# A change to a kernel

A Trainium2 kernel in Tile. Each change is traced through the code before it is run; then its result is given, and at the end why.

## The inputs

From the reference program:

~~~python
kernel_name = 'mk_vit_tower_d1_tok_img256_e98e00'
~~~

The reference program's inputs, by name, type and shape:

~~~text
x: float32 [4, 64, 512, 64]
L0_tok_W: float32 [256, 1152]
L0_attn_Wq: float32 [256, 256]
L0_attn_bq: float32 [256]
L0_attn_Wk: float32 [256, 256]
L0_attn_bk: float32 [256]
L0_attn_Wv: float32 [256, 256]
L0_attn_bv: float32 [256]
L0_attn_decay: float32 [256]
L0_attn_ln1_g: float32 [256]
L0_attn_ln1_b: float32 [256]
L0_attn_W1: float32 [1024, 256]
L0_attn_b1: float32 [1024]
L0_attn_W2: float32 [256, 1024]
L0_attn_b2: float32 [256]
L0_attn_ln2_g: float32 [256]
L0_attn_ln2_b: float32 [256]
L0_ffn_router_w: float32 [8, 256]
L0_ffn_w1: float32 [8, 256, 256]
L0_ffn_b1: float32 [8, 256]
L0_ffn_w2: float32 [8, 256, 256]
L0_ffn_b2: float32 [8, 256]
~~~

## The kernel

This version passes the check below.

~~~python
from contextlib import ExitStack
from itertools import zip_longest
import numpy as np
import concourse.bass as bass
import concourse.tile as tile
from concourse import mybir
from concourse.bass import ts
from concourse.masks import make_identity
from concourse._compat import with_exitstack
F32 = mybir.dt.float32
I32 = mybir.dt.int32
AF = mybir.ActivationFunctionType
ALU = mybir.AluOpType
AX = mybir.AxisListType
P = 128
PATCH, STRIDE = 16, 8
NF = PATCH // 2 + 1
EPS = 1e-5
TERMS = list(range(NF)) + [NF + f for f in range(1, NF - 1)]
BQ, BK, BV, DEC, G1, B1, G2, B2, MB1, EB1 = 0, 2, 4, 6, 8, 10, 12, 14, 16, 24
@with_exitstack
def vit_tower_kernel(
    ctx: ExitStack,
    tc: tile.TileContext,
    x: bass.AP,
    coef: bass.AP,
    wtok: bass.AP,
    wqkv: bass.AP,
    vecs: bass.AP,
    w1: bass.AP,
    w2: bass.AP,
    mb2: bass.AP,
    rw: bass.AP,
    wex: bass.AP,
    route_c: bass.AP,
    out: bass.AP,
):
    nc = tc.nc
    B, NBLK, _, XW = x.shape
    D = wtok.shape[1]
    C = P // 2
    H = w1.shape[1]
    E = rw.shape[1]
    KD, KH = D // P, H // P
    J = STRIDE // 2
    TT = 4
    BLK = TT * P
    U = TT // 2
    NV = 8
    NE = XW // (J * NV) // 2 + 1
    NO = NE - 1
    NT = len(TERMS)
    S = 2 * P
    NW = wex.shape[1]
    NB = B * NBLK
    NTOK = NB * BLK
    RW = D + 4
    FIRST, DIFF, SECOND, NUMBER = D, D + 1, D + 2, D + 3
    PERB = 2 * BLK // S
    FULL = [max(0, PERB * n - (E - 1)) for n in range(NB)]
    FULL.append(PERB * NB + E - 1)
    REG = NTOK + S
    SPARE = E - 1
    ROWS = E * REG + SPARE * S
    KMAX = FULL[NB] - FULL[NB - 1]
    const = ctx.enter_context(tc.tile_pool(name="const", bufs=1))
    xpool = ctx.enter_context(tc.tile_pool(name="xp", bufs=2))
    def load_x(i):
        xb = xpool.tile([P, XW], F32, name="xb")
        nc.sync.dma_start(out=xb, in_=x[i // NBLK, i % NBLK])
        return xb
    weff = const.tile([P, 2 * J, D], F32)
    wsum = const.tile([P, J, D], F32)
    with tc.tile_pool(name="prep", bufs=1) as prep:
        cf = prep.tile([P, 8, NT], F32)
        nc.sync.dma_start(out=cf, in_=coef)
        wf = prep.tile([P, NT, D], F32)
        wv = wtok.rearrange("(r c) d -> c r d", c=C)
        for h in range(2):
            rows = slice(h * C, (h + 1) * C)
            nc.sync.dma_start(out=wf[rows, 0:NF, :], in_=wv[:, 0:NF, :])
            nc.sync.dma_start(out=wf[rows, NF:NT, :], in_=wv[:, NF + 1 : 2 * NF - 1, :])
        xs = {0: load_x(0)}
        eo = prep.tile([P, 2, J, D], F32)
        freq = list(range(NF)) + list(range(1, NF - 1))
        for odd in range(2):
            terms = [r for r in range(NT) if freq[r] % 2 == odd]
            for j in range(J):
                eng = nc.vector
                for r in terms:
                    if r == terms[0]:
                        eng.tensor_scalar(eo[:, odd, j, :], wf[:, r, :], cf[:, j, r : r + 1], None, ALU.mult)
                    else:
                        eng.scalar_tensor_tensor(
                            eo[:, odd, j, :], wf[:, r, :], cf[:, j, r : r + 1], eo[:, odd, j, :], ALU.mult, ALU.add
                        )
            if odd == 0:
                nc.scalar.mul(wsum, eo[:, 0], 2.0)
        nc.vector.tensor_tensor(weff[:, 0:J, :], eo[:, 0], eo[:, 1], ALU.add)
        nc.vector.tensor_tensor(weff[:, J:, :], eo[:, 0], eo[:, 1], ALU.subtract)
    vec = const.tile([P, vecs.shape[1]], F32)
    nc.sync.dma_start(out=vec, in_=vecs)
    wqkv_sb = const.tile([P, 3, KD, D], F32)
    nc.sync.dma_start(out=wqkv_sb, in_=wqkv.rearrange("w (k p) d -> p w k d", p=P))
    w1_sb = const.tile([P, KD, H], F32)
    nc.sync.dma_start(out=w1_sb, in_=w1.rearrange("(k p) h -> p k h", p=P))
    w2_sb = const.tile([P, KH, D], F32)
    nc.sync.dma_start(out=w2_sb, in_=w2.rearrange("(k p) d -> p k d", p=P))
    rw_sb = const.tile([P, KD, E], F32)
    nc.sync.dma_start(out=rw_sb, in_=rw.rearrange("(k p) e -> p k e", p=P))
    mb2_sb = const.tile([P, D], F32)
    nc.sync.dma_start(out=mb2_sb, in_=mb2.partition_broadcast(P))
    rc = const.tile([P, 2, P], F32)
    nc.sync.dma_start(out=rc, in_=route_c)
    ident = const.tile([P, P], F32)
    make_identity(nc, ident)
    mhalf = const.tile([P, 2, TT], F32)
    nc.gpsimd.memset(mhalf, -0.5)
    key0 = const.tile([P, TT, E], F32)
    for e in range(E):
        nc.gpsimd.memset(key0[:, :, e : e + 1], float(E - e))
    tile_f = const.tile([1, KMAX], F32)
    nc.gpsimd.iota(tile_f, pattern=[[1, KMAX]], base=0, channel_multiplier=0, allow_small_or_imprecise_dtypes=True)
    ones_e = const.tile([1, E], F32)
    nc.gpsimd.memset(ones_e, 1.0)
    euler = const.tile([P, TT], F32)
    nc.gpsimd.memset(euler, float(np.e))
    first = const.tile([P, E + 1], F32)
    for e in range(E + 1):
        nc.gpsimd.memset(first[:, e : e + 1], float(e * REG))
    cnt = const.tile([P, E], F32)
    nc.gpsimd.tensor_copy(cnt, first[:, :E])
    taken = const.tile([1, E], F32)
    nc.gpsimd.memset(taken, 0.0)
    none = const.tile([P, 2, RW], F32)
    nc.gpsimd.memset(none, 0.0)
    nc.gpsimd.iota(
        none[:, :, NUMBER : NUMBER + 1].bitcast(I32), pattern=[[1, 2]], base=NTOK, channel_multiplier=2
    )
    dram = ctx.enter_context(tc.tile_pool(name="dram", bufs=1, space=bass.MemoryType.DRAM))
    one = ctx.enter_context(tc.tile_pool(name="one", bufs=1))
    two = ctx.enter_context(tc.tile_pool(name="two", bufs=2))
    three = ctx.enter_context(tc.tile_pool(name="three", bufs=3))
    four = ctx.enter_context(tc.tile_pool(name="four", bufs=4))
    six = ctx.enter_context(tc.tile_pool(name="six", bufs=6))
    five = ctx.enter_context(tc.tile_pool(name="five", bufs=5))
    small = ctx.enter_context(tc.tile_pool(name="small", bufs=2))
    p_mm = ctx.enter_context(tc.tile_pool(name="p_mm", bufs=4, space=bass.MemoryType.PSUM))
    p_tm = ctx.enter_context(tc.tile_pool(name="p_tm", bufs=3, space=bass.MemoryType.PSUM))
    p_sm = ctx.enter_context(tc.tile_pool(name="p_sm", bufs=1, space=bass.MemoryType.PSUM))
    class Norm:
        def __init__(self):
            self.st = small.tile([P, TT, 6], F32, name="st")
            self.mv = small.tile([P, TT, 2], F32, name="mv")
        def stats(self, src, t):
            nc.vector.bn_stats(self.st[:, t, :], src[:, t, :])
            nc.vector.bn_aggr(self.mv[:, t, :], self.st[:, t, :])
        def factors(self, twice=False):
            n = 2 if twice else 1
            self.rstd = small.tile([P, n, TT], F32, name=f"rstd{n}")
            nc.gpsimd.tensor_scalar(self.rstd[:, 0, :], self.mv[:, :, 1], EPS, None, ALU.add)
            if twice:
                nc.gpsimd.tensor_scalar(
                    self.rstd[:, 1, :], self.mv[:, :, 1], 1.0 + EPS, EPS * EPS, ALU.mult, ALU.add
                )
            nc.gpsimd.tensor_tensor(self.rstd, self.rstd, mhalf[:, 0:n, :], ALU.pow)
        def apply(self, dst, src, i=0):
            for t in range(TT):
                nc.vector.tensor_scalar(
                    dst[:, t, :D],
                    src[:, t, :],
                    self.mv[:, t, 0:1],
                    self.rstd[:, i, t : t + 1],
                    ALU.subtract,
                    ALU.mult,
                )
    def to_features(dst, src, g=None, b=None, scan=False):
        for k in range(KD):
            ps = p_mm.tile([P, BLK], F32, name="mm")
            for t in range(TT):
                nc.tensor.transpose(ps[:, ts(t, P)], src[:, t, ts(k, P)], ident)
            if g is None:
                nc.scalar.copy(dst[:, k, :], ps)
            else:
                into = dst[:, k, :]
                if scan:
                    into = into.rearrange("p (u q r) -> p u r q", u=U, r=2)
                    ps = ps.rearrange("p (u r q) -> p u r q", u=U, r=2)
                nc.scalar.activation(
                    into, ps, AF.Identity, bias=vec[:, b + k : b + k + 1], scale=vec[:, g + k : g + k + 1]
                )
    def feature_mm(w, rhs, m):
        ps = p_mm.tile([P, BLK], F32, name="mm")
        for k in range(KD):
            nc.tensor.matmul(ps, lhsT=w[:, k, ts(m, P)], rhs=rhs[:, k, :], start=k == 0, stop=k == KD - 1)
        return ps
    carry = const.tile([P, KD], F32)
    class Block:
        def __init__(self, i):
            self.i = i
        def differences(self, xb):
            self.xb = xb
            ev = xb[:, : J * NV * NE].rearrange("p (j v n) -> p j v n", j=J, v=NV)
            od = xb[:, J * NV * NE :].rearrange("p (j v n) -> p j v n", j=J, v=NV)
            self.xd = one.tile([P, 2, J, NV, NO], F32, name="xd")
            nc.vector.tensor_tensor(self.xd[:, 0], ev[:, :, :, :NO], od, ALU.subtract)
            nc.vector.tensor_tensor(self.xd[:, 1], ev[:, :, :, 1:], od, ALU.subtract)
        def embed(self):
            od = self.xb[:, J * NV * NE :].rearrange("p (j w) -> p j w", j=J)
            xd = self.xd.rearrange("p i j v n -> p i j (v n)")
            self.h = three.tile([P, TT, D], F32, name="h")
            ps = p_tm.tile([P, U, D], F32, name="tm")
            for u in range(U):
                for j in range(J):
                    nc.tensor.matmul(
                        ps[:, u, :], lhsT=od[:, j, ts(u, P)], rhs=wsum[:, j, :], start=j == 0, stop=j == J - 1
                    )
            ms = one.tile([P, U, D], F32, name="ms")
            nc.scalar.copy(ms, ps)
            norm = Norm()
            for u in range(U):
                yield
                ps = p_tm.tile([P, 2, D], F32, name="tm")
                for i in range(2):
                    for j in range(J):
                        nc.tensor.matmul(
                            ps[:, i, :],
                            lhsT=xd[:, i, j, ts(u, P)],
                            rhs=weff[:, i * J + j, :],
                            start=j == 0,
                            stop=j == J - 1,
                        )
                nc.vector.tensor_tensor(
                    self.h[:, ts(u, 2), :], ps, ms[:, u : u + 1, :].to_broadcast([P, 2, D]), ALU.add
                )
                for i in range(2):
                    norm.stats(self.h, 2 * u + i)
            norm.factors(twice=True)
            self.z = one.tile([P, TT, D], F32, name="z")
            self.zz = one.tile([P, TT, D], F32, name="zz")
            norm.apply(self.zz, self.h, 1)
            norm.apply(self.z, self.h, 0)
        def features1(self):
            self.hT = two.tile([P, KD, BLK], F32, name="hT")
            to_features(self.hT, self.zz, G1, B1, scan=True)
        def retention(self, m):
            if m == 0:
                self.kv = one.tile([P, KD, BLK], F32, name="kv")
                self.ret = one.tile([P, KD, BLK], F32, name="ret")
            ks = two.tile([P, BLK], F32, name="ks")
            at = slice(m, m + 1)
            pk = feature_mm(wqkv_sb[:, 1], self.hT, m)
            nc.scalar.activation(ks, pk, AF.Identity, bias=vec[:, BK + m : BK + m + 1])
            pv = feature_mm(wqkv_sb[:, 2], self.hT, m)
            nc.vector.scalar_tensor_tensor(
                self.kv[:, m, :], pv, vec[:, BV + m : BV + m + 1], ks, ALU.add, ALU.mult
            )
            nc.vector.tensor_tensor_scan(
                ks,
                vec[:, DEC + m : DEC + m + 1].to_broadcast([P, BLK]),
                self.kv[:, m, :],
                0.0 if self.i % NBLK == 0 else carry[:, at],
                ALU.mult,
                ALU.add,
            )
            nc.vector.tensor_copy(carry[:, at], ks[:, BLK - 1 : BLK])
            pq = feature_mm(wqkv_sb[:, 0], self.hT, m)
            nc.vector.scalar_tensor_tensor(
                self.ret[:, m, :], pq, vec[:, BQ + m : BQ + m + 1], ks, ALU.add, ALU.mult
            )
        def residual(self):
            norm = Norm()
            for u in range(U):
                ps = p_tm.tile([P, 2, D], F32, name="tm")
                for i in range(2):
                    for k in range(KD):
                        nc.tensor.transpose(
                            ps[:, i, ts(k, P)], self.ret[:, k, u * 2 * P + i : (u + 1) * 2 * P : 2], ident
                        )
                nc.vector.tensor_tensor(self.z[:, ts(u, 2), :], ps, self.z[:, ts(u, 2), :], ALU.add)
                for i in range(2):
                    norm.stats(self.z, 2 * u + i)
            norm.factors()
            self.zz = one.tile([P, TT, D], F32, name="zz")
            norm.apply(self.zz, self.z)
            nc.vector.tensor_tensor(self.h, self.h, self.z, ALU.add)
            nc.vector.tensor_tensor(self.h, self.h, mb2_sb.unsqueeze(1).to_broadcast([P, TT, D]), ALU.add)
        def features2(self):
            self.hT = two.tile([P, KD, BLK], F32, name="hT")
            to_features(self.hT, self.zz, G2, B2)
        def mlp_in(self, m):
            if m == 0:
                self.aT = one.tile([P, KH, BLK], F32, name="aT")
            ps = feature_mm(w1_sb, self.hT, m)
            nc.scalar.activation(self.aT[:, m, :], ps, AF.Relu, bias=vec[:, MB1 + m : MB1 + m + 1])
        def mlp_out(self, u):
            if u == 0:
                self.norm = Norm()
            ps = p_tm.tile([P, 2, D], F32, name="tm")
            for i in range(2):
                for k in range(KH):
                    nc.tensor.matmul(
                        ps[:, i, :],
                        lhsT=self.aT[:, k, ts(u * 2 + i, P)],
                        rhs=w2_sb[:, k, :],
                        start=k == 0,
                        stop=k == KH - 1,
                    )
            nc.vector.tensor_tensor(self.h[:, ts(u, 2), :], ps, self.h[:, ts(u, 2), :], ALU.add)
            for i in range(2):
                self.norm.stats(self.h, u * 2 + i)
            if u == U - 1:
                self.norm.factors()
                self.tok = two.tile([P, TT, RW], F32, name="tok")
                self.norm.apply(self.tok, self.h)
                nc.vector.tensor_tensor(self.h, self.h, self.tok[:, :, :D], ALU.add)
                to = out[ts(self.i, BLK), :].rearrange("(u q r) d -> q u (r d)", q=P, r=2)
                self.stored = nc.sync.dma_start(out=to, in_=self.h.rearrange("p (u r) d -> p u (r d)", r=2))
                unordered("sums", self.stored, ())
                nc.gpsimd.iota(
                    self.tok[:, :, NUMBER : NUMBER + 1].bitcast(I32),
                    pattern=[[2 * P, U], [1, 2]],
                    base=self.i * BLK,
                    channel_multiplier=2,
                )
        def features3(self):
            self.tokT = one.tile([P, KD, BLK], F32, name="tokT")
            to_features(self.tokT, self.tok)
        def logits(self, t):
            if t == 0:
                self.lg = p_sm.tile([P, TT, E], F32, name="sm")
            for k in range(KD):
                nc.tensor.matmul(
                    self.lg[:, t, :],
                    lhsT=self.tokT[:, k, ts(t, P)],
                    rhs=rw_sb[:, k, :],
                    start=k == 0,
                    stop=k == KD - 1,
                )
        def choose(self):
            ps = self.lg
            shape = [P, TT, E]
            def wide(a):
                return a.unsqueeze(2).to_broadcast(shape)
            lg = small.tile(shape, F32, name="lg")
            top = small.tile([P, TT], F32, name="top")
            first_key = self.tok[:, :, FIRST]
            nc.vector.tensor_copy(lg, ps)
            nc.vector.tensor_reduce(top, lg, AX.X, ALU.max)
            nc.vector.tensor_tensor(lg, lg, wide(top), ALU.subtract)
            key = small.tile(shape, F32, name="key")
            self.oh = oh = small.tile([P, 2, TT, E], F32, name="oh")
            nc.vector.scalar_tensor_tensor(key, lg, 0.0, key0, ALU.is_equal, ALU.mult)
            nc.vector.tensor_reduce(first_key, key, AX.X, ALU.max)
            nc.vector.tensor_tensor(oh[:, 0], key, wide(first_key), ALU.is_equal)
            nc.vector.scalar_tensor_tensor(lg, oh[:, 0], -3.0e38, lg, ALU.mult, ALU.add)
            second = small.tile([P, TT], F32, name="second")
            nc.vector.tensor_reduce(second, lg, AX.X, ALU.max)
            nc.vector.tensor_tensor(key, lg, wide(second), ALU.is_equal)
            nc.vector.tensor_tensor(key, key, key0, ALU.mult)
            nc.vector.tensor_reduce(top, key, AX.X, ALU.max)
            nc.vector.tensor_tensor(oh[:, 1], key, wide(top), ALU.is_equal)
            self.both = small.tile(shape, F32, name="both")
            nc.vector.tensor_tensor(self.both, oh[:, 0], oh[:, 1], ALU.add)
            self.ex = small.tile([P, TT], F32, name="ex")
            nc.gpsimd.tensor_tensor(self.ex, euler, second, ALU.pow)
        def place(self):
            oh = self.oh
            ps = p_sm.tile([P, 2, TT, E], F32, name="sm")
            for i in range(2):
                nc.tensor.matmul(ps[:, i], lhsT=rc[:, i, :], rhs=self.both, start=True, stop=True)
            before = small.tile([P, TT, E], F32, name="before")
            nc.vector.tensor_copy(before[:, 0, :], cnt)
            for t in range(TT):
                to = cnt if t == TT - 1 else before[:, t + 1, :]
                nc.vector.tensor_tensor(to, ps[:, 1, t, :], before[:, t, :], ALU.add)
            nc.vector.tensor_tensor(before, ps[:, 0], before, ALU.add)
            nc.vector.tensor_tensor(oh, oh, before.unsqueeze(1).to_broadcast([P, 2, TT, E]), ALU.mult)
            row = small.tile([P, 2, TT], I32, name="row")
            rowf = small.tile([P, 2, TT], F32, name="rowf")
            nc.vector.tensor_reduce(rowf, oh, AX.X, ALU.add)
            nc.vector.tensor_copy(row, rowf)
            share = small.tile([P, TT], F32, name="share")
            nc.vector.tensor_scalar(share, self.ex, 1.0, None, ALU.add)
            nc.vector.reciprocal(share, share)
            nc.vector.tensor_tensor(self.tok[:, :, SECOND], share, self.ex, ALU.mult)
            nc.vector.tensor_tensor(self.tok[:, :, DIFF], share, self.tok[:, :, SECOND], ALU.subtract)
            writes = []
            for t in range(TT):
                for c in range(2):
                    write = nc.gpsimd.indirect_dma_start(
                        out=xbuf,
                        out_offset=bass.IndirectOffsetOnAxis(ap=row[:, c, t : t + 1], axis=0),
                        in_=self.tok[:, t, :],
                        in_offset=None,
                    )
                    unordered("rows", write, ())
                    writes.append(write)
            if self.i == 0:
                spare = xbuf[E * REG :, :].rearrange("(i p c) d -> p i (c d)", i=SPARE, p=P)
                to = none.rearrange("p c d -> p (c d)").unsqueeze(1).to_broadcast([P, SPARE, 2 * RW])
                write = nc.sync.dma_start(out=spare, in_=to)
                unordered("rows", write, ())
                writes.append(write)
                write = nc.sync.dma_start(
                    out=out[NTOK:, :].rearrange("(p c) d -> p c d", p=P), in_=none[:, :, :D]
                )
                unordered("sums", write, ())
            if self.i == NB - 1:
                ends = small.tile([1, E], I32, name="ends")
                nc.vector.tensor_copy(ends, cnt[0:1, :])
                for e in range(E):
                    end = nc.sync.value_load(ends[:, e : e + 1], min_val=e * REG, max_val=e * REG + NTOK)
                    to = xbuf[bass.ds(end, S), :].rearrange("(p c) d -> p c d", p=P)
                    write = nc.sync.dma_start(out=to, in_=none)
                    unordered("rows", write, ())
                    writes.append(write)
            return writes
    def after(what, others):
        for other in others:
            tc.add_manual_dep(
                what.ins,
                other.ins.name,
                mybir.DependencyInfo(mybir.DependencyClass.Sync, mybir.DependencyReason.DATA),
                reason="rows",
            )
    def unordered(name, what, others):
        tc.declare_no_dep(what.ins, group=name, keep=[o.ins for o in others], reason="rows of their own")
        after(what, others)
        tc.add_to_no_dep_group(name, what.ins)
    xbuf = dram.tile([ROWS, RW], F32, name="xbuf")
    def take(n, block, writes):
        k = FULL[n] - FULL[n - 1]
        if not k:
            return
        full = small.tile([1, E], F32, name="full")
        nc.vector.tensor_tensor(full, cnt[0:1, :], first[0:1, :E], ALU.subtract)
        if n == NB:
            nc.vector.tensor_scalar(full, full, float(S - 1), None, ALU.add)
        whole = small.tile([1, E], I32, name="whole")
        nc.vector.tensor_copy(whole, full)
        nc.vector.tensor_scalar(whole, whole, S.bit_length() - 1, None, ALU.arith_shift_right)
        nc.vector.tensor_copy(full, whole)
        nc.vector.tensor_tensor(full, full, taken, ALU.subtract)
        upto = small.tile([1, E + 1], F32, name="upto")
        nc.vector.memset(upto[:, 0:1], 0.0)
        nc.vector.tensor_tensor_scan(upto[:, 1:], ones_e, full, 0.0, ALU.mult, ALU.add)
        base = small.tile([1, E + 1], F32, name="base")
        nc.vector.tensor_tensor(base[:, :E], taken, upto[:, :E], ALU.subtract)
        nc.vector.tensor_scalar(base[:, E:], upto[:, E:], -1.0, None, ALU.mult)
        nc.vector.scalar_tensor_tensor(base, base, float(S), first[0:1, :], ALU.mult, ALU.add)
        step = small.tile([1, E], F32, name="step")
        nc.vector.tensor_tensor(step, base[:, 1:], base[:, :E], ALU.subtract)
        shape = [1, k, E]
        past = small.tile([1, KMAX, E], F32, name="past")[:, :k, :]
        nc.vector.tensor_tensor(
            past,
            tile_f[:, :k].unsqueeze(2).to_broadcast(shape),
            upto[:, 1:].unsqueeze(1).to_broadcast(shape),
            ALU.is_ge,
        )
        table_f = small.tile([1, 2, KMAX], F32, name="table_f")[:, :, :k]
        nc.vector.tensor_reduce(table_f[:, 0, :], past, AX.X, ALU.add)
        nc.vector.tensor_tensor(past, past, step.unsqueeze(1).to_broadcast(shape), ALU.mult)
        nc.vector.tensor_reduce(table_f[:, 1, :], past, AX.X, ALU.add)
        nc.vector.scalar_tensor_tensor(
            table_f[:, 1, :], tile_f[:, :k], float(S), table_f[:, 1, :], ALU.mult, ALU.add
        )
        table = four.tile([1, 2, KMAX], I32, name="table")[:, :, :k]
        nc.vector.tensor_scalar(table[:, 0, :], table_f[:, 0, :], float(P), float((E - 1) * P), ALU.mult, ALU.min)
        nc.vector.tensor_scalar(table[:, 1, :], table_f[:, 1, :], base[:, 0:1], None, ALU.add)
        if n < NB:
            nc.vector.tensor_scalar(upto, upto, float(k), None, ALU.min)
            nc.vector.tensor_tensor(taken, taken, upto[:, 1:], ALU.add)
            nc.vector.tensor_tensor(taken, taken, upto[:, :E], ALU.subtract)
        for t in range(k):
            tiles.append(Tile(table, t, block, writes if t == 0 else []))
    AHEAD = 4
    tiles = []
    added = []
    class Tile:
        def __init__(self, table, t, block, writes):
            self.table, self.t, self.block, self.writes = table, t, block, writes
        def load(self):
            t = self.t
            wrow = nc.sync.value_load(self.table[:, 0, t : t + 1], min_val=0, max_val=(E - 1) * P)
            row = nc.sync.value_load(self.table[:, 1, t : t + 1], min_val=0, max_val=ROWS - S)
            self.xg = six.tile([P, 2, RW], F32, name="xg")
            read = nc.sync.dma_start(
                out=self.xg, in_=xbuf[bass.ds(row, S), :].rearrange("(c p) d -> p c d", p=P)
            )
            unordered("rows", read, self.writes)
            self.w = five.tile([P, NW], F32, name="w")
            nc.sync.dma_start(out=self.w, in_=wex[bass.ds(wrow, P), :])
        def turn(self):
            ps = p_mm.tile([P, KD, 2, P], F32, name="mm")
            for k in range(KD):
                for c in range(2):
                    nc.tensor.transpose(ps[:, k, c, :], self.xg[:, c, ts(k, P)], ident)
            self.xT = two.tile([P, KD, S], F32, name="xT")
            nc.scalar.copy(self.xT, ps.rearrange("p k c q -> p k (c q)"))
        def enter(self):
            self.ge = two.tile([P, KD, S], F32, name="ge")
            ps = p_mm.tile([P, KD, S], F32, name="mm")
            for m in range(KD):
                for k in range(KD):
                    nc.tensor.matmul(
                        ps[:, m, :],
                        lhsT=self.w[:, k * D + m * P : k * D + (m + 1) * P],
                        rhs=self.xT[:, k, :],
                        start=k == 0,
                        stop=k == KD - 1,
                    )
            for m in range(KD):
                nc.scalar.activation(
                    self.ge[:, m, :], ps[:, m, :], AF.Gelu, bias=self.w[:, 5 * D + m : 5 * D + m + 1]
                )
        def leave(self):
            w = self.w
            ps = p_tm.tile([P, 2, D], F32, name="tm")
            for c in range(2):
                for k in range(KD):
                    nc.tensor.matmul(
                        ps[:, c, :],
                        lhsT=self.ge[:, k, ts(c, P)],
                        rhs=w[:, (2 + k) * D : (3 + k) * D],
                        start=k == 0,
                        stop=k == KD - 1,
                    )
            share = small.tile([P, 2], F32, name="tile_share")
            tag = w[:, 5 * D + KD : 5 * D + KD + 1]
            nc.vector.scalar_tensor_tensor(
                share, self.xg[:, :, FIRST], tag, self.xg[:, :, DIFF], ALU.is_equal, ALU.mult
            )
            nc.vector.tensor_tensor(share, share, self.xg[:, :, SECOND], ALU.add)
            y = two.tile([P, 2, D], F32, name="y")
            nc.vector.tensor_tensor(y, ps, w[:, 4 * D : 5 * D].unsqueeze(1).to_broadcast([P, 2, D]), ALU.add)
            for c in range(2):
                nc.vector.tensor_scalar(y[:, c, :], y[:, c, :], share[:, c : c + 1], None, ALU.mult)
            before = added[-2:] + [self.block.stored]
            for c in range(2):
                add = nc.gpsimd.indirect_dma_start(
                    out=out,
                    out_offset=bass.IndirectOffsetOnAxis(
                        ap=self.xg[:, c, NUMBER : NUMBER + 1].bitcast(I32), axis=0
                    ),
                    in_=y[:, c, :],
                    in_offset=None,
                    compute_op=ALU.add,
                )
                unordered("sums", add, before)
                added.append(add)
    at = dict(load=0, turn=0, enter=0, leave=0)
    def advance(what, upto):
        while at[what] < min(upto, len(tiles)):
            getattr(tiles[at[what]], what)()
            at[what] += 1
    def expert_step():
        n = at["enter"]
        advance("load", n + AHEAD)
        advance("turn", n + 2)
        advance("enter", n + 1)
        advance("leave", n)
    blocks = [Block(i) for i in range(NB)]
    LEFT = 12
    def slot(left=LEFT):
        if len(tiles) - at["enter"] > left:
            expert_step()
    MANUAL = {
        mybir.EngineType.SP,
        mybir.EngineType.PE,
        mybir.EngineType.DVE,
        mybir.EngineType.Activation,
    }
    with tc.manual_schedule(engines=MANUAL):
        xs[1] = load_x(1)
        blocks[0].differences(xs.pop(0))
        for i in range(NB + 2):
            new = blocks[i] if i < NB else None
            mid = blocks[i - 1] if 1 <= i <= NB else None
            old = blocks[i - 2] if i >= 2 else None
            embed = new.embed() if new else iter(())
            next(embed, None)
            if mid:
                mid.features2()
            next(embed, None)
            if old:
                old.features3()
            next(embed, None)
            slot(LEFT if new else 0)
            for m in range(KH):
                if mid:
                    mid.mlp_in(m)
                if old and m < TT:
                    old.logits(m)
                if m == TT - 1:
                    slot(LEFT if new else 0)
                    if old:
                        old.choose()
                if new and m == KH - 2:
                    new.features1()
            if not mid:
                slot(0)
            if old:
                take(old.i + 1, old, old.place())
            if i + 1 < NB:
                blocks[i + 1].differences(xs.pop(i + 1))
                if i + 2 < NB:
                    xs[i + 2] = load_x(i + 2)
            if new:
                for m in range(KD):
                    new.retention(m)
                slot()
            if mid:
                mid.mlp_out(0)
            if new:
                new.residual()
                slot()
            if mid:
                mid.mlp_out(1)
            if mid and not new:
                slot(0)
                slot(0)
        while at["leave"] < len(tiles):
            expert_step()
def _dft():
    t = np.arange(PATCH)[:, None]
    f = np.arange(NF)[None, :]
    a = 2 * np.pi * ((t * f) % PATCH) / PATCH
    full = np.concatenate([np.cos(a), -np.sin(a)], axis=1) / np.sqrt(PATCH)
    full = full[:, TERMS].reshape(2, 2, 4, len(TERMS)).transpose(1, 0, 2, 3).reshape(2, 8, len(TERMS))
    return np.ascontiguousarray(np.repeat(full, 64, axis=0).astype(np.float32))
def _experts(w1, w2, b1, b2):
    E, D, _ = w1.shape
    parts = [w.reshape(E, -1, P, D).transpose(0, 2, 1, 3).reshape(E, P, -1) for w in (w1, w2)]
    tag = np.repeat(np.arange(E, 0, -1, dtype=np.float32)[:, None, None], P, axis=1)
    parts += [np.repeat(b2[:, None, :], P, axis=1), b1.reshape(E, -1, P).transpose(0, 2, 1), tag]
    return np.concatenate(parts, axis=2).reshape(E * P, -1)
def _segments(x):
    B, C, T, V = x.shape
    x = np.concatenate([x, np.repeat(x[:, :, -1:], STRIDE, axis=2)], axis=2)
    x = x.reshape(B, C, T // STRIDE + 1, 2, STRIDE // 2, V // 8, 8).transpose(0, 5, 3, 1, 4, 6, 2)
    parts = [x[..., 0::2], x[..., 1::2]]
    parts = [p.reshape(B, V // 8, 2 * C, -1) for p in parts]
    return np.concatenate(parts, axis=3)
def kernel(**inputs):
    import concourse.bacc as bacc
    from concourse.bass_utils import run_bass_kernel_spmd
    a = {k.removeprefix("L0_"): np.asarray(v) for k, v in inputs.items()}
    def columns(v):
        return v.reshape(-1, P).T
    vecs = [
        columns(a[n])
        for n in (
            "attn_bq",
            "attn_bk",
            "attn_bv",
            "attn_decay",
            "attn_ln1_g",
            "attn_ln1_b",
            "attn_ln2_g",
            "attn_ln2_b",
            "attn_b1",
            "ffn_b1",
        )
    ]
    given = {
        "x": _segments(a["x"]),
        "coef": _dft(),
        "wtok": a["tok_W"].T,
        "wqkv": np.stack([a["attn_Wq"].T, a["attn_Wk"].T, a["attn_Wv"].T]),
        "vecs": np.concatenate(vecs, axis=1),
        "w1": a["attn_W1"].T,
        "w2": a["attn_W2"].T,
        "mb2": a["attn_b2"],
        "rw": a["ffn_router_w"].T,
        "wex": _experts(a["ffn_w1"], a["ffn_w2"], a["ffn_b1"], a["ffn_b2"]),
        "route_c": np.stack([np.triu(np.ones((P, P)), 1), np.ones((P, P))], axis=1).astype(np.float32),
    }
    B, C, T, V = a["x"].shape
    nc = bacc.Bacc("TRN2", target_bir_lowering=False, num_devices=1)
    arrays, args = {}, []
    for name, v in given.items():
        arrays[f"in_{name}"] = np.ascontiguousarray(v)
        args.append(nc.dram_tensor(f"in_{name}", v.shape, F32, kind="ExternalInput").ap())
    n, D = B * V * (T // STRIDE), a["tok_W"].shape[0]
    shape = (n + 256, D)
    args.append(nc.dram_tensor("out_0", shape, F32, kind="ExternalOutput").ap())
    with tile.TileContext(nc) as tc:
        vit_tower_kernel(tc, *args)
    r = run_bass_kernel_spmd(nc, [arrays], core_ids=[0])
    return np.asarray(r.results[0]["out_0"])[:n].reshape(B, -1, D)
~~~

## The check

Each version is built for the chip and then run in the instruction-level simulator with its race detector on. The run must end, and the outputs must be finite and agree with the reference within bounds. A version can fail by a data race, a semaphore race, a deadlock, NaN or inf, wrong values, a read of memory that it has not written, or a refusal by the build. The simulator fills memory that was never written with NaN and refuses most reads of bytes that still belong to an earlier tile. Tile gives a tile its slot at its first write; tiles of one tag take their slots in the order in which the code first writes them, while other ready work may be reordered; a deadlock over slots is found when the kernel is built.

## Change 1, to the kernel above

~~~diff
--- before.py
+++ after.py
@@ -9,6 +9,7 @@
 from concourse._compat import with_exitstack
 F32 = mybir.dt.float32
 I32 = mybir.dt.int32
+U16 = mybir.dt.uint16
 AF = mybir.ActivationFunctionType
 ALU = mybir.AluOpType
 AX = mybir.AxisListType
@@ -311,14 +312,18 @@
                 self.norm.stats(self.h, u * 2 + i)
             if u == U - 1:
                 self.norm.factors()
-                self.tok = two.tile([P, TT, RW], F32, name="tok")
+                self.tok = one.tile([P, TT, D], F32, name="tok")
                 self.norm.apply(self.tok, self.h)
-                nc.vector.tensor_tensor(self.h, self.h, self.tok[:, :, :D], ALU.add)
+                nc.vector.tensor_tensor(self.h, self.h, self.tok, ALU.add)
+                self.row = two.tile([P, TT, RW], F32, name="row")
+                halves = self.tok.rearrange("p t d -> p (t d)").bitcast(U16).rearrange("p (t d i) -> p t d i", t=TT, i=2)
+                for i in range(2):
+                    nc.scalar.copy(self.row.bitcast(U16)[:, :, i * D : (i + 1) * D], halves[:, :, :, 1 - i])
                 to = out[ts(self.i, BLK), :].rearrange("(u q r) d -> q u (r d)", q=P, r=2)
                 self.stored = nc.sync.dma_start(out=to, in_=self.h.rearrange("p (u r) d -> p u (r d)", r=2))
                 unordered("sums", self.stored, ())
                 nc.gpsimd.iota(
-                    self.tok[:, :, NUMBER : NUMBER + 1].bitcast(I32),
+                    self.row[:, :, NUMBER : NUMBER + 1].bitcast(I32),
                     pattern=[[2 * P, U], [1, 2]],
                     base=self.i * BLK,
                     channel_multiplier=2,
@@ -344,7 +349,7 @@
                 return a.unsqueeze(2).to_broadcast(shape)
             lg = small.tile(shape, F32, name="lg")
             top = small.tile([P, TT], F32, name="top")
-            first_key = self.tok[:, :, FIRST]
+            first_key = self.row[:, :, FIRST]
             nc.vector.tensor_copy(lg, ps)
             nc.vector.tensor_reduce(top, lg, AX.X, ALU.max)
             nc.vector.tensor_tensor(lg, lg, wide(top), ALU.subtract)
@@ -372,34 +377,34 @@
             before = small.tile([P, TT, E], F32, name="before")
             nc.vector.tensor_copy(before[:, 0, :], cnt)
             for t in range(TT):
-                to = cnt if t == TT - 1 else before[:, t + 1, :]
-                nc.vector.tensor_tensor(to, ps[:, 1, t, :], before[:, t, :], ALU.add)
+                upto = cnt if t == TT - 1 else before[:, t + 1, :]
+                nc.vector.tensor_tensor(upto, ps[:, 1, t, :], before[:, t, :], ALU.add)
             nc.vector.tensor_tensor(before, ps[:, 0], before, ALU.add)
             nc.vector.tensor_tensor(oh, oh, before.unsqueeze(1).to_broadcast([P, 2, TT, E]), ALU.mult)
-            row = small.tile([P, 2, TT], I32, name="row")
+            to = small.tile([P, 2, TT], I32, name="to")
             rowf = small.tile([P, 2, TT], F32, name="rowf")
             nc.vector.tensor_reduce(rowf, oh, AX.X, ALU.add)
-            nc.vector.tensor_copy(row, rowf)
+            nc.vector.tensor_copy(to, rowf)
             share = small.tile([P, TT], F32, name="share")
             nc.vector.tensor_scalar(share, self.ex, 1.0, None, ALU.add)
             nc.vector.reciprocal(share, share)
-            nc.vector.tensor_tensor(self.tok[:, :, SECOND], share, self.ex, ALU.mult)
-            nc.vector.tensor_tensor(self.tok[:, :, DIFF], share, self.tok[:, :, SECOND], ALU.subtract)
+            nc.vector.tensor_tensor(self.row[:, :, SECOND], share, self.ex, ALU.mult)
+            nc.vector.tensor_tensor(self.row[:, :, DIFF], share, self.row[:, :, SECOND], ALU.subtract)
             writes = []
             for t in range(TT):
                 for c in range(2):
                     write = nc.gpsimd.indirect_dma_start(
                         out=xbuf,
-                        out_offset=bass.IndirectOffsetOnAxis(ap=row[:, c, t : t + 1], axis=0),
-                        in_=self.tok[:, t, :],
+                        out_offset=bass.IndirectOffsetOnAxis(ap=to[:, c, t : t + 1], axis=0),
+                        in_=self.row[:, t, :],
                         in_offset=None,
                     )
                     unordered("rows", write, ())
                     writes.append(write)
             if self.i == 0:
                 spare = xbuf[E * REG :, :].rearrange("(i p c) d -> p i (c d)", i=SPARE, p=P)
-                to = none.rearrange("p c d -> p (c d)").unsqueeze(1).to_broadcast([P, SPARE, 2 * RW])
-                write = nc.sync.dma_start(out=spare, in_=to)
+                zeros = none.rearrange("p c d -> p (c d)").unsqueeze(1).to_broadcast([P, SPARE, 2 * RW])
+                write = nc.sync.dma_start(out=spare, in_=zeros)
                 unordered("rows", write, ())
                 writes.append(write)
                 write = nc.sync.dma_start(
@@ -411,8 +416,8 @@
                 nc.vector.tensor_copy(ends, cnt[0:1, :])
                 for e in range(E):
                     end = nc.sync.value_load(ends[:, e : e + 1], min_val=e * REG, max_val=e * REG + NTOK)
-                    to = xbuf[bass.ds(end, S), :].rearrange("(p c) d -> p c d", p=P)
-                    write = nc.sync.dma_start(out=to, in_=none)
+                    pad = xbuf[bass.ds(end, S), :].rearrange("(p c) d -> p c d", p=P)
+                    write = nc.sync.dma_start(out=pad, in_=none)
                     unordered("rows", write, ())
                     writes.append(write)
             return writes
@@ -485,20 +490,20 @@
             t = self.t
             wrow = nc.sync.value_load(self.table[:, 0, t : t + 1], min_val=0, max_val=(E - 1) * P)
             row = nc.sync.value_load(self.table[:, 1, t : t + 1], min_val=0, max_val=ROWS - S)
-            self.xg = six.tile([P, 2, RW], F32, name="xg")
-            read = nc.sync.dma_start(
-                out=self.xg, in_=xbuf[bass.ds(row, S), :].rearrange("(c p) d -> p c d", p=P)
-            )
+            self.xh = six.tile([P, 2 * KD, S], U16, name="xh")
+            rows = xbuf[bass.ds(row, S), :]
+            read = nc.sync.dma_start(out=self.xh, in_=rows.bitcast(U16)[:, : 2 * D], transpose=True)
             unordered("rows", read, self.writes)
             self.w = five.tile([P, NW], F32, name="w")
             nc.sync.dma_start(out=self.w, in_=wex[bass.ds(wrow, P), :])
+            self.xg = six.tile([P, 2, RW - D], F32, name="xg")
+            read = nc.sync.dma_start(out=self.xg, in_=rows[:, D:].rearrange("(c p) d -> p c d", p=P))
+            unordered("rows", read, self.writes)
         def turn(self):
-            ps = p_mm.tile([P, KD, 2, P], F32, name="mm")
-            for k in range(KD):
-                for c in range(2):
-                    nc.tensor.transpose(ps[:, k, c, :], self.xg[:, c, ts(k, P)], ident)
             self.xT = two.tile([P, KD, S], F32, name="xT")
-            nc.scalar.copy(self.xT, ps.rearrange("p k c q -> p k (c q)"))
+            halves = self.xT.rearrange("p k s -> p (k s)").bitcast(U16).rearrange("p (k s i) -> p k s i", k=KD, i=2)
+            for i in range(2):
+                nc.scalar.copy(halves[:, :, :, 1 - i], self.xh[:, i * KD : (i + 1) * KD, :])
         def enter(self):
             self.ge = two.tile([P, KD, S], F32, name="ge")
             ps = p_mm.tile([P, KD, S], F32, name="mm")
@@ -530,9 +535,9 @@
             share = small.tile([P, 2], F32, name="tile_share")
             tag = w[:, 5 * D + KD : 5 * D + KD + 1]
             nc.vector.scalar_tensor_tensor(
-                share, self.xg[:, :, FIRST], tag, self.xg[:, :, DIFF], ALU.is_equal, ALU.mult
+                share, self.xg[:, :, FIRST - D], tag, self.xg[:, :, DIFF - D], ALU.is_equal, ALU.mult
             )
-            nc.vector.tensor_tensor(share, share, self.xg[:, :, SECOND], ALU.add)
+            nc.vector.tensor_tensor(share, share, self.xg[:, :, SECOND - D], ALU.add)
             y = two.tile([P, 2, D], F32, name="y")
             nc.vector.tensor_tensor(y, ps, w[:, 4 * D : 5 * D].unsqueeze(1).to_broadcast([P, 2, D]), ALU.add)
             for c in range(2):
@@ -542,7 +547,7 @@
                 add = nc.gpsimd.indirect_dma_start(
                     out=out,
                     out_offset=bass.IndirectOffsetOnAxis(
-                        ap=self.xg[:, c, NUMBER : NUMBER + 1].bitcast(I32), axis=0
+                        ap=self.xg[:, c, NUMBER - D : NUMBER - D + 1].bitcast(I32), axis=0
                     ),
                     in_=y[:, c, :],
                     in_offset=None,
~~~

### Trace

1. Hunks in the diff's order.
- A `U16` name is added.
- `mlp_out`: `tok` becomes `[P, TT, D]` in pool `one`. A new `row` tile `[P, TT, RW]` F32 in pool `two` gets 16-bit halves by two ScalarE copies. The iota goes into `row`.
- `choose`: `first_key` moves to `row`.
- `place`: local names change (`upto`, `to`, `zeros`, `pad`). SECOND, DIFF and the scatter source move to `row`.
- `load`: `xg` shrinks to `[P, 2, 4]`. A new `xh` `[P, 2*KD, S]` U16 in pool `six` is filled by a transposing DMA.
- `turn`: PE transposes and a PSUM tile go, and two ScalarE copies build `xT`.
- `leave`: column indices shift by `-D`.

2. Sizes. `BQ, BK` at 0 and 2 give KD = 2 and D = 256. `MB1, EB1` at 16 and 24 give KH = 8 and H = 1024. RW = 260, S = 256, TT = 4, and FIRST..NUMBER = 256..259. In 16-bit units a row is 520 wide, of which 512 are features.

3. Do the halves come back in the right places? `halves[:, :, :, 1 - i]` with i=0 takes the second 16 bits of each word, the high half, into `row` u16 columns 0..255. With i=1 the low half goes to 256..511. Columns 512..519 are the four bookkeeping words, so nothing overlaps. The transposed load is meant to give `xh[p, k, s]` = u16 column k*128+p of row s. So chunks 0,1 are high halves of features 0..255 and chunks 2,3 are low halves. `turn` writes chunks 0,1 to `halves[..., 1]` and chunks 2,3 to `halves[..., 0]`. The order round-trips, and `xT[p, k, s]` matches the old c-major row order, s = c*128+q.

4. Does ScalarE keep the bits? The Trainium skill's ScalarE page states fp32 internal compute. A uint16 value read as an integer is below 2^16, so conversion to fp32 and back is exact. Both operands are in SBUF, with patterns `[P, 4, 256]` or `[P, 2, 256]`, and both sides of the copies have equal shapes.

5. Who writes each byte of `row` before the scatter reads it? Columns 0..255 come from the two copies, and 259 from the iota. Column 256 is the `first_key` reduce in `choose`. Columns 258 then 257 are written in `place` before the indirect DMA is traced. All 260 are written under the new name, and `Block.row` is an attribute set one iteration before `choose`. In `place` the local `to` is the I32 offset tile and is no longer overwritten by the loops, so no later scatter sees a wrong object.

6. Can `tok` with one slot block? Block 0 writes it in iteration 1 at `mlp_out(1)`. It is read by the `h` add and the copies there, and by `features3` early in iteration 2. Block 1 writes its `tok` at `mlp_out(1)` later in iteration 2. The last block has no successor. Every reader precedes the next writer in code order, so the slot frees. `row` of block 0 is scattered in `place` of iteration 2, before block 1's successor needs a slot, and two slots cover it.

7. Slots in `load`. At `expert_step` n, loads reach n+3. `xh` n+3 reuses slot n-3, whose `turn` is long traced. `xg` n+3 likewise reuses n-3, whose `leave` came earlier. `w` reuses n-2, left in the preceding step. No cycle appears. At the start, tiles 0..3 load and turns 0..1 follow.

8. Are the DRAM accesses ordered? Tile t=0 passes `self.writes` to both reads, so the SP queue waits for the scatters before issuing the transpose. The `xg` read carries the same manual waits. Tiles with t>0 have an empty list, but they are issued by SP after those waits. The two reads cover u16 0..511 and F32 256..259 of the same rows and write different tiles. Later blocks' scatters go to other rows, so they do not race these reads.

9. Is the transposing DMA legal? The DMA page wants HWDGE, an SBUF destination, 2-byte data, a partition count multiple of 16 and 32-byte alignment. The SP queue, `xh` with 128 partitions, U16 and 256 rows meet that, although its dtype line names bf16 and fp16. That page also warns that two transposing streams corrupt each other. Only SP transposes here, so there is one stream. Whether the builder takes a 2-D source against a 3-D `xh`, with a register-held start, is not printed, and the Trainium skill does not say.

10. Space. `xh` is 2048 B x 6 = 12288 and the small `xg` about 192, against 12480 for the old `xg`: no growth. `row` replaces the old `tok` at 2 x 4160, and the new `tok` adds 4096. The big tiles come to about 191 KB with it. The table tiles depend on E. The growth is small, so the sum is not pursued.

11. PSUM. `turn` loses a `p_mm` tile and its PE transposes. The `mm` tag keeps its other writers in code order, and `xT` is now released to PE by two ScalarE writes that cover both halves of every word. No wait is orphaned.

12. What do the bytes look like to the F32-typed instructions between? The scatter reads `in_=self.row[:, t, :]`, an F32 view, and writes F32 `xbuf`. Words 0..127 hold pairs of high halves. The upper half carries the exponent of a real feature, so these are finite. Words 128..255 hold pairs of low halves: bits 31..16 are the low mantissa bits of feature 2j+1. Their exponent field is bits 14..7 of an essentially arbitrary 16-bit value.

13. How often is that field 255? About 1 word in 256. With 128 such words per token, roughly every second token has a word that is NaN or inf as F32. A block has 512 tokens, so around 256 such words appear in the first block's scatter, and each token is scattered twice. Does anything remove them? The copies write U16 and are finite in that type, and the transpose reads U16. Only the scatter handles the words as F32 values, with no bitcast on `in_` or `out`.

14. Does the old code carry such words? `NUMBER` is a small int32, a subnormal as F32, and normalized tokens are finite. So non-finite F32 words first arise with this change. As a bit copy they do no arithmetic harm, and step 3 restores the values before PE reads them. Whether the simulator tests a DMA's elements for finiteness is not printed. The check does fail on NaN or inf on the way, and it fills unwritten memory with NaN.

15. Weighing. Arithmetic, ordering, slots and space close. Two points stay open: the builder's acceptance of the 3-D transpose, and the F32 scatter of scrambled low halves. The second presents NaN patterns on every schedule, in block 0's `place`, before any expert tile is loaded. The forecast is NaN or inf on the way at that scatter, with a pass close behind if DMA payloads are treated as plain bytes.

Verdict before the run: it produces NaN or inf (chance of passing: 45 in 100).

### Result

The version produced NaN or inf.

~~~text
NonfiniteError: row_615 has 55 nan elements, 0.16526442307692307%
~~~

## Trying a fix

Steps 12 to 15 found it. The 55 nan elements at 0.16526442307692307% make 33280, or 128 * 260: one scatter operand `self.row[:, t, :]`, read as F32. Both sides of that copy must be integer views, which keep the halves and their transposed load.

~~~diff
--- before.py
+++ after.py
@@ -395,7 +395,7 @@
                 for c in range(2):
                     write = nc.gpsimd.indirect_dma_start(
-                        out=xbuf,
+                        out=xbuf[:, :].bitcast(I32),
                         out_offset=bass.IndirectOffsetOnAxis(ap=to[:, c, t : t + 1], axis=0),
-                        in_=self.row[:, t, :],
+                        in_=self.row[:, t, :].bitcast(I32),
                         in_offset=None,
                     )
~~~

Read as I32, no word of the scatter can be NaN or inf. The element size, the 260-element row and the offsets stay the same, and no cast arises. The other F32 views of `xbuf` touch only finite words, and the transpose reads U16. The new risk is an indirect DMA that refuses a bitcast DRAM destination. The transposed layout and the ordering of its reads may also hide a fault. A pass is likelier than not. Chance of passing: 77 in 100.

The patched version passed the check.

The run confirms that with integer views on both sides of the scatter the check passes, transposed load included; the patched version was not run on a chip. The patch only quiets the check: the same bytes move as before, with no order added and no part of the change given up. The two views were tested together, so neither is proven needed alone. The printed code shows no other F32 view of the low-half words to mend.

## Why change 1 failed

The rule comes from the message: this checker tests a DMA's F32 source for finiteness even where its bits are only carried. The first kernel scattered real float tokens, which protected this scatter.

There was no wrong data to cure. The Trainium skill's DMA page makes memcpy the default operation, with a cast where dtypes differ, and both sides were F32, so a chip would be expected to carry the bits unchanged. With both sides I32 they are still equal.

The trace in hindsight. Steps 12 and 13 decided it, and they hold: words 128..255 hold pairs of low halves, and the scatter carries them as F32 with no bitcast.

Step 14 left open whether DMA payloads are tested for finiteness, so the forecast there rested on a guess; the result settles that `row` is tested. Step 9's doubt about the transposing read into `xh` is settled: the build took it, and the patched version, which leaves `load` as it was, gave values within bounds in the simulator. Step 10's space sum, left unfinished, is settled by the build.

To carry over. Where a change packs 16-bit halves into a tile declared F32, work out what its words mean as F32 and whether any instruction, a plain DMA included, still reads them as F32; this checker rejects NaN patterns in a DMA's F32 source even when the bytes are only moved.
